# Re-timing of the shared-PSUM-bank schedule, the mask constants and the mask-transpose issue in a pipelined graph-attention plus layernorm kernel

A Trainium2 kernel in raw Bass, reviewed for correctness before it was run.

## The reference

~~~python
import numpy as np
import jax
import jax.numpy as jnp
def _softmax(x, axis=-1):
    return jax.nn.softmax(x, axis=axis)
def _gelu(x):
    return jax.nn.gelu(x, approximate=True)
def _silu(x):
    return jax.nn.silu(x)
def _sigmoid(x):
    return jax.nn.sigmoid(x)
def _layernorm(x, axis=-1, eps=1e-05):
    m = jnp.mean(x, axis=axis, keepdims=True)
    v = jnp.var(x, axis=axis, keepdims=True)
    return (x - m) / jnp.sqrt(v + eps)
def _scatter_add(tgt, idx, src, axis=0):
    return tgt.at[idx].add(src)
def _segment_sum(src, seg, n):
    return jax.ops.segment_sum(src, seg, n)
kernel_name = 'mk_adj_resnorm_d1_adj_r2_1f7e69'
def setup_inputs(seed: int=0):
    np.random.seed(seed)
    _w = jnp.asarray
    def _rec_inputs():
        import jax
        import jax.numpy as jnp
        _gk = jax.random.key(seed)
        x = -0.0001071 + 1.001 * jax.random.normal(jax.random.fold_in(_gk, 1), (8, 1500, 64), jnp.float32)
        _w = (1.0 + jnp.arange(1500, dtype=jnp.float32)) ** (-0.5)
        _w = _w / _w.mean()
        _pij = jnp.clip(0.0106667 * _w[:, None] * _w[None, :], 0.0, 1.0)
        _a = jax.random.uniform(jax.random.fold_in(_gk, 2), (8, 1500, 1500)) < _pij
        _af = _a.astype(jnp.float32)
        adj = _af
        return (x, adj)
    x, adj = _rec_inputs()
    def _L0_gnn_setup():
        import jax, jax.numpy as jnp
        import numpy as np
        B, N, F = (2, 1500, 64)
        H, OUT, ATT = (4, 16, 16)
        DENSITY = 0.01
        key = jax.random.key(seed)
        ks = jax.random.split(key, 6)
        h = jax.random.normal(ks[0], (B, N, F), dtype=jnp.float32)
        a = (jax.random.uniform(ks[1], (B, N, N)) < DENSITY).astype(jnp.float32)
        glorot = lambda k, shape: jax.random.uniform(k, shape, jnp.float32, -1.0, 1.0) * jnp.sqrt(6.0 / (shape[-2] + shape[-1]))
        kernel = glorot(ks[2], (H, F, OUT))
        attention_kernel = glorot(ks[3], (H, F, ATT))
        attention_kernel_2 = glorot(ks[4], (H, F, ATT))
        bias = jax.random.normal(ks[5], (1, 1, H, OUT), dtype=jnp.float32) * 0.01
        return {'h': h, 'a': a, 'kernel': kernel, 'attention_kernel': attention_kernel, 'attention_kernel_2': attention_kernel_2, 'bias': bias}
    _L0_gnn_all = _L0_gnn_setup()
    _L0_gnn_in = {k: v for k, v in _L0_gnn_all.items() if k in ('kernel', 'attention_kernel', 'attention_kernel_2', 'bias')}
    del _L0_gnn_all
    return {'x': x, 'adj': adj, 'L0_gnn_kernel': _L0_gnn_in['kernel'], 'L0_gnn_attention_kernel': _L0_gnn_in['attention_kernel'], 'L0_gnn_attention_kernel_2': _L0_gnn_in['attention_kernel_2'], 'L0_gnn_bias': _L0_gnn_in['bias']}
def reference(x, adj, L0_gnn_kernel, L0_gnn_attention_kernel, L0_gnn_attention_kernel_2, L0_gnn_bias):
    import jax
    import jax.numpy as jnp
    def _L0_gnn_ref(h, a, kernel, attention_kernel, attention_kernel_2, bias):
        import jax, jax.numpy as jnp
        import numpy as np
        B, N, F = (2, 1500, 64)
        H, OUT, ATT = (4, 16, 16)
        DENSITY = 0.01
        feats = jnp.einsum('bnf,hfo->bhno', h, kernel)
        f_self = jnp.einsum('bnf,hfd->hbnd', h, attention_kernel)
        f_other = jnp.einsum('bnf,hfd->hbdn', h, attention_kernel_2)
        a_h = a[None]
        scores = jnp.einsum('hbnd,hbdm->hbnm', f_self, f_other)
        masked = a_h * scores
        masked = jnp.where(masked >= 0, masked, 0.2 * masked)
        masked = masked / jnp.sqrt(jnp.float32(ATT))
        masked = masked + jnp.where(a_h == 0, jnp.float32(-1000000000.0), jnp.float32(0.0))
        attn = jax.nn.softmax(masked, axis=-1)
        attn = attn * jnp.where(a_h == 0, jnp.float32(0.0), jnp.float32(1.0))
        attn = jnp.transpose(attn, (1, 0, 2, 3))
        node_features = jnp.einsum('bhnm,bhmo->bhno', attn, feats)
        node_features = node_features + jnp.transpose(bias, (0, 2, 1, 3))
        node_features = jax.nn.relu(node_features)
        node_features = jnp.transpose(node_features, (0, 2, 1, 3))
        return node_features.reshape(-1, N, H * OUT)
    x = _layernorm(x + _L0_gnn_ref(x, adj, L0_gnn_kernel, L0_gnn_attention_kernel, L0_gnn_attention_kernel_2, L0_gnn_bias), axis=-1)
    return x
_drawn_inputs = setup_inputs
def setup_inputs(seed=0):
    import zlib
    import numpy as np
    out = dict(_drawn_inputs(seed))
    spreads = {}
    factors = {'L0_gnn_bias': 7.56}
    for name, (base, spread) in spreads.items():
        noise = np.random.default_rng([zlib.crc32(name.encode()), seed]).standard_normal(out[name].shape)
        drawn = base * np.exp(spread * noise) if base else spread * noise
        out[name] = jnp.asarray(drawn.astype(out[name].dtype))
    for name, factor in factors.items():
        out[name] = (out[name] * factor).astype(out[name].dtype)
    return out
~~~

## The kernel before

This version deadlocked:

~~~text
DeadlockException: Deadlock detected!
simulate(): machine quiescent with 54 timeline(s) still parked — deadlock:
  core 0 I-10044: parked on SemWait { wait: SyncWait { sync_type: semaphore, id: 113, ant_name: Some("scored"), wait_mode: sem_ge_imm, wait_value: Some(33), wait_reg: None }, receive_overhead_ns: 7 }
  core 0 I-10046: parked on DeviceAcquire { device: Engine { engine: DVE, component: WAIT_STAGE }, role: OTHER, parts: DeviceParts { mask: 65535, mode: 0 } }
  core 0 I-10048: parked on DeviceAcquire { device: Engine { engine: DVE, component: WAIT_STAGE }, role: OTHER, parts: DeviceParts { mask: 65535, mode: 0 } }
  core 0 I-10050: parked on DeviceAcquire { device: Engine { engine: DVE, component: WAIT_STAGE }, role: OTHER, parts: DeviceParts { mask: 65535, mode: 0 } }
  core 0 I-10052: parked on DeviceAcquire { device: Engine { engine: DVE, component: WAIT_STAGE }, role: OTHER, parts: DeviceParts { mask: 65535, mode: 0 } }
  core 0 I-10054: parked on DeviceAcquire { device: Engine { engine: DVE, component: WAIT_STAGE }, role: OTHER, parts: DeviceParts { mask: 65535, mode: 0 } }
  core 0 I-10056: parked on DeviceAcquire { device: Engine { engine: DVE, component: WAIT_STAGE }, role: OTHER, parts: DeviceParts { mask: 65535, mode: 0 } }
  core 0 I-10058: parked on DeviceAcquire { device: Engine { engine: DVE, component: WAIT_STAGE }, role: OTHER, parts: DeviceParts { mask: 65535, mode: 0 } }
[cut]
~~~

~~~python
from contextlib import ExitStack
import concourse.bass as bass
from concourse import mybir
F32 = mybir.dt.float32
BF16 = mybir.dt.bfloat16
I16 = mybir.dt.int16
I32 = mybir.dt.int32
ALU = mybir.AluOpType
ACT = mybir.ActivationFunctionType
AX_X = mybir.AxisListType.X
P = 128
B, N, F, H, D = 8, 1500, 64, 4, 16
NT = 12
NPAD = NT * P
TAIL = N - (NT - 1) * P
SJ = 4
NS = NT // SJ
W = SJ * P
WIDTH = (W, W, N - 2 * W)
HF = H * D
OW = 32
PAIRS = 2
SV = NT * PAIRS
VB = NS * SV
GB = NS * NT
BUFS = 3
PROBS = 4
BIG = 2.0 ** 100
GAIN = 4.0
LOW = 0.05
EPS = 1e-5
EDGE_BITS, NO_EDGE_BITS = 16512.0, -1152.0
FLOOR = 2.0 ** -100
SELF_PART = (0, 0, 1, 1, 0, 2)
OTHER_PART = (0, 1, 0, 1, 2, 0)
KR = D * len(SELF_PART)
SAFE = 60.0
ROOT_STEPS = 3
ROOT = 3 + 3 * ROOT_STEPS
NEWTON = NS + ROOT - 1
SPLITS = 6 * NS
MAXIMA = NT * H
PARTS = 7
CONSTS = 5
STACK_DMAS = 2 * len(SELF_PART)
TAIL_CUT = 80
EDGE_INCS = (16 * NS, 16 * NS, 16 * NS, 16 * (NS + 1))
TURNS = 16 * SJ
XT_ROUNDS = 2
PROJ_ROUNDS = XT_ROUNDS + NS
VALS_ROUNDS = PROJ_ROUNDS + 2
PREP_ROUNDS = VALS_ROUNDS + 2
ROUNDS = PREP_ROUNDS + NS
VALUES_LAG = 2
PREP_AT = [24, 27, 31, 33, 35, 40, 43, 56, 60]
OUT_AT = 5
NUMER_AT = 3
FINISH_AT = (None, 7, 8, 9, 10, 11, 12, 13, 21)
ROOT_AT = 25
_USES = [n for _, n in sorted([(v, n) for n, v in enumerate(PREP_AT)]
                              + [(SV * k + OUT_AT, -1 - k) for k in range(NS)])]
PREP_PLACE = [1 + _USES.index(k) for k in range(PREP_ROUNDS)]
OUT_PLACE = [1 + _USES.index(-1 - k) for k in range(NS)]
OUT_PLACE_LAST = [1, 2, 3]
def gat_layer(nc, x, adj, w_feat, w_self, w_other, bias, out):
    with ExitStack() as ctx:
        def sb(name, shape, dt):
            return ctx.enter_context(nc.sbuf_tensor(name, shape, dt))
        def sem(name):
            return ctx.enter_context(nc.semaphore(name))
        w_proj = sb("w_proj", [F, 2 * HF], F32)
        w_val = sb("w_val", [F, HF], F32)
        bias_rep = sb("bias_rep", [P, HF], F32)
        ident = sb("ident", [P, P], F32)
        head_sum = sb("head_sum", [P, OW], F32)
        x_sb = [sb(f"x_sb{p}", [P, NT, F], F32) for p in range(2)]
        xT = sb("xT", [F, NPAD], F32)
        proj = sb("proj", [P, NPAD], F32)
        rest = sb("rest", [P, NPAD], F32)
        parts = [sb(f"part{k}", [P, NPAD], BF16) for k in range(3)]
        self_st = [sb(f"self_st{p}", [KR + 3, H, NPAD], BF16) for p in range(2)]
        other_st = [sb(f"other_st{p}", [KR, H, NPAD], BF16) for p in range(2)]
        vals = [sb(f"vals{p}", [P, NT, H, OW], F32) for p in range(2)]
        edges = [sb(f"edges{j}", [P, N], F32) for j in range(SJ)]
        mask = [sb(f"mask{j}", [P, NPAD], BF16) for j in range(SJ)]
        maskT = [sb(f"maskT{k}", [P, NT, W], BF16) for k in range(2)]
        probs = sb("probs", [P, PROBS, H, W], F32)
        o_sb = sb("o_sb", [P, W], F32)
        den = sb("den", [P, SJ * H], F32)
        rden = sb("rden", [P, SJ * H], F32)
        ob = sb("ob", [P, SJ, HF], F32)
        yb = sb("yb", [P, SJ, HF], F32)
        sq = sb("sq", [P, SJ, HF], F32)
        mean = sb("mean", [P, SJ], F32)
        cent = [sb(f"cent{p}", [P, NT, HF], F32) for p in range(2)]
        var = sb("var", [P, NT], F32)
        rstd = sb("rstd", [P, NT], F32)
        nwt = sb("nwt", [P, NT], F32)
        norm = sb("norm", [P, P], F32)
        flag_f = sb("flag_f", [P, 2 * H + 4], F32)
        safe = [sb(f"safe{p}", [1, 1], I32) for p in range(2)]
        row_max = sb("row_max", [P, P], F32)
        row_tmp = sb("row_tmp", [P, P], F32)
        max_part = [sb(f"max_part{k}", [MAXIMA, P], BF16) for k in range(3)]
        shift_w = sb("shift_w", [KR + 3, P], BF16)
        parts_dram = nc.dram_tensor("parts_dram", (3, P, NPAD), BF16).ap()
        z = ctx.enter_context(nc.psum_tensor("z", [P, 2 * BUFS, 512], F32))
        numer = ctx.enter_context(nc.psum_tensor("numer", [P, 512], F32))
        misc = ctx.enter_context(nc.psum_tensor("misc", [P, 512], F32))
        weights_in = sem("weights_in")
        x_in = sem("x_in")
        edges_in = [sem(f"edges_in{j}") for j in range(SJ)]
        consts = sem("consts")
        misc_full = sem("misc_full")
        misc_free = sem("misc_free")
        splits = sem("splits")
        stacks_in = sem("stacks_in")
        mask_made = sem("mask_made")
        mask_in = sem("mask_in")
        scored = sem("scored")
        masked = sem("masked")
        lifted = sem("lifted")
        expd = sem("expd")
        pv_done = sem("pv_done")
        numer_free = sem("numer_free")
        resid = sem("resid")
        squared = sem("squared")
        epi = sem("epi")
        mean_ready = sem("mean_ready")
        centered = sem("centered")
        newton = sem("newton")
        rstd_ready = sem("rstd_ready")
        normed = sem("normed")
        pads = sem("pads")
        x_pads = sem("x_pads")
        mask_pads = sem("mask_pads")
        ident_ready = sem("ident_ready")
        vals_init = sem("vals_init")
        parts_out = sem("parts_out")
        flag = sem("flag")
        safe_ready = sem("safe_ready")
        big_adj_in = sem("big_adj_in")
        big_scored = sem("big_scored")
        big_read = sem("big_read")
        big_max = sem("big_max")
        big_turned = sem("big_turned")
        big_parts = sem("big_parts")
        shift_in = sem("shift_in")
        gate = sem("gate")
        stored = [sem(f"stored{p}") for p in range(2)]
        block = ctx.enter_context(nc.Block())
        def at(b, per, n):
            return b * per + n
        def use(b, n):
            return b * ROUNDS + (PREP_ROUNDS - 1 + n)
        def batches(eng, batch):
            batch(0, 0, first=True)
            with eng.Fori(0, B // 2 - 1) as i:
                batch(2 * i + 1, 1)
                batch(2 * i + 2, 0)
            batch(B - 1, 1, last=True)
        @block.sync
        def _(sp):
            def load_x(b, buf):
                sp.dma_start(x_sb[buf][:, 0:NT - 1, :],
                             x[b, 0:(NT - 1) * P, :].rearrange("(j p) f -> p j f", p=P)).then_inc(x_in, 16)
                sp.dma_start(x_sb[buf][0:TAIL, NT - 1, :], x[b, (NT - 1) * P:N, :]).then_inc(x_in, 16)
            def load_edges(b, st, j):
                r0 = (st * SJ + j) * P
                if r0 + P <= N:
                    sp.dma_start(edges[j][:, :], adj[b, r0:r0 + P, :]).then_inc(edges_in[j], 16)
                else:
                    sp.dma_start(edges[j][0:TAIL_CUT, :], adj[b, r0:r0 + TAIL_CUT, :]).then_inc(edges_in[j], 16)
                    sp.dma_start(edges[j][TAIL_CUT:TAIL, :], adj[b, r0 + TAIL_CUT:N, :]).then_inc(edges_in[j], 16)
            def turn(par, st, j):
                rows = P if (st * SJ + j + 1) * P <= N else 96
                sp.dma_start_transpose(maskT[(par + st) % 2][:, :, j * P:j * P + rows],
                                       mask[j][0:rows, :]).then_inc(mask_in, 16)
            def stack(buf, k, done, written):
                sp.wait_ge(splits, done + (NS, 4 * NS, 6 * NS)[k])
                sp.dma_start(parts_dram[k, :, :], parts[k][:, :]).then_inc(parts_out, 16)
                sp.wait_ge(parts_out, written + 16 * (k + 1))
                for g in range(len(SELF_PART)):
                    rows = slice(g * D, (g + 1) * D)
                    if SELF_PART[g] == k:
                        sp.dma_start(self_st[buf][rows, :, :],
                                     parts_dram[k, 0:HF, :].rearrange("(h d) n -> d h n", h=H)).then_inc(stacks_in, 16)
                    if OTHER_PART[g] == k:
                        sp.dma_start(other_st[buf][rows, :, :],
                                     parts_dram[k, HF:2 * HF, :].rearrange("(h d) n -> d h n", h=H)
                                     ).then_inc(stacks_in, 16)
            sp.sem_inc(stored[0], 32)
            sp.sem_inc(stored[1], 32)
            sp.wait_ge(x_pads, 2)
            load_x(0, 0)
            sp.dma_start(w_proj[:, 0:HF].rearrange("f (h d) -> f h d", h=H),
                         w_self.rearrange("h f d -> f h d")).then_inc(weights_in, 16)
            sp.dma_start(w_proj[:, HF:2 * HF].rearrange("f (h d) -> f h d", h=H),
                         w_other.rearrange("h f d -> f h d")).then_inc(weights_in, 16)
            sp.dma_start(w_val[:, :].rearrange("f (h d) -> f h d", h=H),
                         w_feat.rearrange("h f d -> f h d")).then_inc(weights_in, 16)
            sp.dma_start(bias_rep[:, :],
                         bias.rearrange("a b h d -> (a b) (h d)").broadcast_to([P, HF])).then_inc(weights_in, 16)
            for j in range(SJ):
                load_edges(0, 0, j)
            for k in range(3):
                stack(0, k, 0, 0)
            for j in range(SJ):
                sp.wait_ge(mask_made, j + 1)
                turn(0, 0, j)
                load_edges(0, 1, j)
            def large_scores(b, par):
                with sp.Fori(0, NT - 1) as t:
                    sp.wait_ge(big_read, at(b, MAXIMA, 2) + t * H)
                    sp.dma_start(rest[:, 0:N], adj[b, bass.ts(t, P), :]).then_inc(big_adj_in, 16)
                sp.wait_ge(big_read, at(b, MAXIMA, 2 + (NT - 1) * H))
                sp.dma_start(rest[0:TAIL, 0:N], adj[b, (NT - 1) * P:N, :]).then_inc(big_adj_in, 16)
                sp.wait_ge(big_parts, at(b, PARTS, PARTS))
                for k in range(3):
                    sp.dma_start(self_st[par][KR + k:KR + k + 1, :, :].rearrange("p h (j n) -> p (h j) n", n=P),
                                 max_part[k][:, :]).then_inc(shift_in, 16)
            def store(b, par):
                sp.wait_ge(normed, at(b, 1, 2))
                sp.sem_inc(gate, 1)
                sp.dma_start(out[b, 0:(NT - 1) * P, :].rearrange("(j p) f -> p j f", p=P),
                             cent[par][:, 0:NT - 1, :]).then_inc(stored[par], 16)
                sp.dma_start(out[b, (NT - 1) * P:N, :], cent[par][0:TAIL, NT - 1, :]).then_inc(stored[par], 16)
            def batch(b, par, first=False, last=False):
                sp.wait_ge(safe_ready, at(b, 1, 1))
                sp.sem_inc(gate, 1)
                small = sp.value_load(safe[par][0:1, 0:1], min_val=0, max_val=1)
                with sp.If(small == 0):
                    large_scores(b, par)
                with sp.Else():
                    sp.sem_inc(big_adj_in, 16 * NT)
                    sp.sem_inc(shift_in, 16 * 3)
                for st in range(NS):
                    if not (last and st == NS - 1):
                        for j in range(SJ):
                            sp.wait_ge(mask_made, at(b, NT, (st + 1) * SJ + j + 1))
                            if j == 0:
                                sp.wait_ge(masked, at(b, VB, st * SV))
                            sp.sem_inc(gate, 1)
                            turn(par, st + 1, j)
                            if st + 2 < NS:
                                load_edges(b, st + 2, j)
                            elif not last:
                                load_edges(b + 1, st + 2 - NS, j)
                    if st == 0 and not last:
                        sp.wait_ge(resid, at(b, NS, 1))
                        sp.sem_inc(gate, 1)
                        load_x(b + 1, 1 - par)
                    if st == 1 and not last:
                        for k in range(3):
                            stack(1 - par, k, at(b, SPLITS, SPLITS), at(b, 48, 48))
                if not first:
                    store(b - 1, 1 - par)
                if last:
                    store(b, par)
            batches(sp, batch)
            for p in range(2):
                sp.wait_ge(stored[p], 32 * (B // 2) + 32)
        @block.gpsimd
        def _(pool):
            pool.sem_inc(normed, 1)
            pool.memset(ident[:, :], 0.0).then_inc(consts, 1)
            pool.wait_ge(consts, 1)
            pool.affine_select(out=ident[:, :], in_=ident[:, :], compare_op=ALU.not_equal, fill=1.0, base=0,
                               pattern=[[-1, P]], channel_multiplier=1).then_inc(ident_ready, 1)
            for j in range(SJ):
                pool.memset(mask[j][:, N:NPAD].bitcast(I16), NO_EDGE_BITS).then_inc(mask_pads, 1)
            def make_mask(b, st, j):
                i = st * SJ + j
                rows = P if (i % NT + 1) * P <= N else TAIL
                per = EDGE_INCS[j]
                pool.wait_ge(edges_in[j], at(b, per, per + 16 if st == NS else
                                             per if st == NS - 1 else 16 * (st + 1)))
                if i >= SJ:
                    pool.wait_ge(mask_in, at(b, NS * TURNS, st * TURNS))
                pool.sem_inc(gate, 1)
                pool.tensor_scalar(mask[j][0:rows, 0:N].bitcast(I16), edges[j][0:rows, :],
                                   EDGE_BITS - NO_EDGE_BITS, NO_EDGE_BITS, ALU.mult, ALU.add).then_inc(mask_made, 1)
            pool.wait_ge(mask_pads, SJ)
            for j in range(SJ):
                make_mask(0, 0, j)
            pool.memset(head_sum[:, :], 1.0).then_inc(consts, 1)
            pool.wait_ge(consts, 2)
            pool.affine_select(out=head_sum[:, :], in_=head_sum[:, :], compare_op=ALU.is_ge, fill=0.0, base=0,
                               pattern=[[-D, OW]], channel_multiplier=1).then_inc(consts, 1)
            pool.wait_ge(consts, 3)
            pool.affine_select(out=head_sum[:, :], in_=head_sum[:, :], compare_op=ALU.is_ge, fill=0.0, base=D - 1,
                               pattern=[[D, OW]], channel_multiplier=-1).then_inc(consts, 1)
            pool.memset(shift_w[:, :], 1.0).then_inc(consts, 1)
            def split(k, n):
                cols = slice((k % NS) * W, (k % NS + 1) * W)
                step = k // NS
                if k >= NS:
                    pool.wait_ge(splits, n + k - NS + 1)
                if step in (0, 3, 5):
                    src, dst = ((proj, parts[0]), None, None, (rest, parts[1]), None, (rest, parts[2]))[step]
                    pool.sem_inc(gate, 1)
                    pool.tensor_scalar(dst[:, cols], src[:, cols], 1.0, 0.0, ALU.mult, ALU.add).then_inc(splits, 1)
                elif step == 1:
                    pool.tensor_tensor(rest[:, cols], proj[:, cols], parts[0][:, cols],
                                       ALU.subtract).then_inc(splits, 1)
                elif step == 4:
                    pool.tensor_tensor(rest[:, cols], rest[:, cols], parts[1][:, cols],
                                       ALU.subtract).then_inc(splits, 1)
                else:
                    pool.tensor_tensor(proj[:, cols], proj[:, cols], proj[:, cols], ALU.mult).then_inc(splits, 1)
            def center(b, par, st):
                buf = par if st >= 0 else 1 - par
                rows = cent[buf][:, st % NS * SJ:(st % NS + 1) * SJ, :]
                pool.wait_ge(mean_ready, at(b, NS, st + 1))
                if st == 0:
                    pool.wait_ge(stored[par], (b - par) * 16 + 32)
                pool.tensor_tensor(rows, yb[:, :, :], mean[:, :].unsqueeze(2).broadcast_to([P, SJ, HF]),
                                   ALU.subtract).then_inc(centered, 1)
                pool.wait_ge(centered, at(b, NS, st + 1))
                pool.tensor_tensor(sq[:, :, :], rows, rows, ALU.mult).then_inc(squared, 1)
            def scale_rows(b, par):
                pool.wait_ge(rstd_ready, at(b, 1, 1))
                pool.tensor_tensor(cent[par][:, :, :], cent[par][:, :, :],
                                   rstd[:, :].unsqueeze(2).broadcast_to([P, NT, HF]), ALU.mult).then_inc(normed, 1)
            def batch(b, par, first=False, last=False):
                for st in range(NS):
                    if not (last and st == NS - 1):
                        for j in range(SJ):
                            make_mask(b, st + 1, j)
                    if st == 0:
                        if not first:
                            center(b, par, -1)
                    elif st == 1:
                        if not last:
                            pool.wait_ge(parts_out, at(b, 48, 48))
                            for k in range(SPLITS):
                                if k < NS:
                                    pool.wait_ge(misc_free, use(b, PREP_PLACE[XT_ROUNDS + k]) + 1)
                                if k == 2 * NS:
                                    center(b, par, 0)
                                split(k, at(b, SPLITS, SPLITS))
                        else:
                            center(b, par, 0)
                    else:
                        if not first:
                            scale_rows(b - 1, 1 - par)
                        center(b, par, 1)
            batches(pool, batch)
            center(B, 0, -1)
            scale_rows(B - 1, 1)
        @block.tensor
        def _(pe):
            def xT_round(buf, r, n):
                pe.wait_ge(misc_free, n)
                for k in range(3):
                    j = 6 * r + 2 * k
                    m = nc.tensor.transpose(misc[:, k * P:(k + 1) * P],
                                            x_sb[buf][:, j:j + 2, :].rearrange("p j f -> p (j f)"), ident[:, :])
                m.then_inc(misc_full, 1)
            def proj_round(r, n):
                pe.wait_ge(misc_free, n)
                nc.tensor.matmul(misc[:, 0:W], w_proj[:, :], xT[:, r * W:(r + 1) * W],
                                 start=True, stop=True).then_inc(misc_full, 1)
            def vals_round(r, n):
                pe.wait_ge(misc_free, n)
                for c in range(8 * r, min(8 * r + 8, NT)):
                    m = nc.tensor.matmul(misc[:, (c - 8 * r) * HF:(c - 8 * r + 1) * HF], xT[:, c * P:(c + 1) * P],
                                         w_val[:, :], start=True, stop=True)
                m.then_inc(misc_full, 1)
            def norms_round(r, n, split_done):
                pe.wait_ge(misc_free, n)
                if r == 0:
                    pe.wait_ge(splits, split_done - 3 * NS)
                    for k in range(NS):
                        m = nc.tensor.matmul(misc[k * OW:(k + 1) * OW, 0:W], head_sum[:, :],
                                             proj[:, k * W:(k + 1) * W], start=True, stop=True,
                                             skip_group_check=True)
                else:
                    m = nc.tensor.transpose(misc[:, 0:P], norm[:, :], ident[:, :])
                m.then_inc(misc_full, 1)
            def prep_round(buf, r, n, split_done):
                if r < XT_ROUNDS:
                    xT_round(buf, r, n)
                elif r < PROJ_ROUNDS:
                    proj_round(r - XT_ROUNDS, n)
                elif r < VALS_ROUNDS:
                    vals_round(r - PROJ_ROUNDS, n)
                else:
                    norms_round(r - VALS_ROUNDS, n, split_done)
            def out_round(n):
                pe.wait_ge(misc_free, n)
                for j in range(SJ):
                    m = nc.tensor.transpose(misc[:, j * P:(j + 1) * P], o_sb[:, j * P:(j + 1) * P], ident[:, :])
                m.then_inc(misc_full, 1)
            pe.wait_ge(ident_ready, 1)
            pe.wait_ge(x_in, 32)
            for r in range(PREP_ROUNDS):
                if r == XT_ROUNDS:
                    pe.wait_ge(weights_in, 64)
                if r == VALS_ROUNDS:
                    pe.wait_ge(consts, CONSTS)
                    pe.wait_ge(pads, 3)
                prep_round(0, r, r + 1, SPLITS)
            def scores(v, par, i, start):
                st, c, h = v // SV, v // PAIRS % NT, v % PAIRS * 2 + i
                return nc.tensor.matmul(z[:, v % BUFS * 2 + i, 0:WIDTH[st]], other_st[par][0:KR, h, c * P:(c + 1) * P],
                                        self_st[par][0:KR, h, st * W:st * W + WIDTH[st]], start=start, stop=not start,
                                        skip_group_check=True)
            def score(v, b, par):
                pe.wait_ge(expd, at(b, VB, v + 1))
                scores(v, par, 0, True)
                scores(v, par, 1, True).then_inc(scored, 1)
            def lift(v, b, par, large):
                pe.wait_ge(masked, at(b, VB, v + 1))
                for i in range(2):
                    m = scores(v, par, i, False)
                    if large:
                        st, h = v // SV, v % PAIRS * 2 + i
                        m = nc.tensor.matmul(z[:, v % BUFS * 2 + i, 0:WIDTH[st]], shift_w[KR:KR + 3, :],
                                             self_st[par][KR:KR + 3, h, st * W:st * W + WIDTH[st]],
                                             start=False, stop=True, skip_group_check=True)
                m.then_inc(lifted, 1)
            def values(g, b, par):
                st, c = g // NT, g % NT
                pe.wait_ge(expd, at(b, VB, PAIRS * (g + 1) + BUFS))
                if c == 0:
                    pe.wait_ge(numer_free, at(b, NS, st + 1))
                for h in range(H):
                    m = nc.tensor.matmul(numer[h * OW:(h + 1) * OW, 0:WIDTH[st]], vals[par][:, c, h, :],
                                         probs[:, g % PROBS, h, 0:WIDTH[st]], start=c == 0, stop=c == NT - 1,
                                         skip_group_check=True)
                m.then_inc(pv_done, 1)
            def large_tile(b, par, t, t_read):
                for h in range(H):
                    pe.wait_ge(big_read, at(b, MAXIMA, h + 1) + t_read)
                    for k in range(NS):
                        m = nc.tensor.matmul(z[:, 3 * (h % 2) + k, 0:W],
                                             self_st[par][0:KR, h, bass.ts(t, P)],
                                             other_st[par][0:KR, h, k * W:(k + 1) * W], start=True, stop=True,
                                             skip_group_check=True)
                    m.then_inc(big_scored, 1)
            def large_scores(b, par):
                pe.wait_ge(expd, at(b, VB, BUFS))
                pe.sem_inc(gate, 1)
                with pe.Fori(0, NT) as t:
                    large_tile(b, par, t, t * H)
                pe.wait_ge(big_parts, at(b, PARTS, 3))
                nc.tensor.transpose(z[:, 0, 0:P], row_max[:, :], ident[:, :]).then_inc(big_turned, 1)
                pe.wait_ge(big_parts, at(b, PARTS, PARTS))
            def pairs(b, par, first, last, large):
                for v in range(VB):
                    score(v, b, par)
                    if v == 1 and not first:
                        values(GB - 1, b - 1, 1 - par)
                    if v >= 1:
                        lift(v - 1, b, par, large)
                    g = v // PAIRS - VALUES_LAG
                    if v % PAIRS == 0 and g >= 0:
                        values(g, b, par)
                    if v in PREP_AT and not last:
                        n = PREP_AT.index(v)
                        if n == 0:
                            pe.wait_ge(x_in, at(b, 32, 64))
                        prep_round(1 - par, n, use(b, PREP_PLACE[n]), at(b, SPLITS, 2 * SPLITS))
                    if v % SV == OUT_AT and not (first and v == OUT_AT):
                        k = v // SV
                        pe.wait_ge(numer_free, at(b, NS, k + 1))
                        out_round(use(b, (OUT_PLACE_LAST if last else OUT_PLACE)[k]))
                values(GB - 2, b, par)
                lift(VB - 1, b, par, large)
            def batch(b, par, first=False, last=False):
                pe.wait_ge(stacks_in, at(b, 16 * STACK_DMAS, 16 * STACK_DMAS))
                pe.wait_ge(safe_ready, at(b, 1, 1))
                pe.sem_inc(gate, 1)
                small = pe.value_load(safe[par][0:1, 0:1], min_val=0, max_val=1)
                with pe.If(small == 0):
                    large_scores(b, par)
                    pe.wait_ge(shift_in, at(b, 16 * 3, 16 * 3))
                    pairs(b, par, first, last, large=True)
                with pe.Else():
                    pe.sem_inc(big_scored, MAXIMA)
                    pe.sem_inc(big_turned, 1)
                    pairs(b, par, first, last, large=False)
            batches(pe, batch)
            values(GB - 1, B - 1, 1)
            pe.wait_ge(numer_free, at(B, NS, 1))
            out_round(use(B - 1, NS + 1))
        @block.scalar
        def _(act):
            act.sem_inc(expd, BUFS)
            act.sem_inc(misc_free, 1)
            act.sem_inc(numer_free, 1)
            def take(buf, r, n):
                act.wait_ge(misc_full, n)
                if r < XT_ROUNDS:
                    for k in range(2):
                        m = nc.scalar.copy(
                            xT[:, 6 * P * r:6 * P * (r + 1)].rearrange("f (j k n) -> f j k n", k=2, n=P)[:, :, k, :],
                            misc[k * F:(k + 1) * F, 0:3 * P].rearrange("f (j n) -> f j n", n=P))
                    m.then_inc(misc_free, 1)
                elif r < PROJ_ROUNDS:
                    s0 = (r - XT_ROUNDS) * W
                    nc.scalar.copy(proj[:, s0:s0 + W], misc[:, 0:W]).then_inc(misc_free, 1)
                else:
                    c0 = 8 * (r - PROJ_ROUNDS)
                    c1 = min(c0 + 8, NT)
                    nc.scalar.copy(vals[buf][:, c0:c1, :, 0:D],
                                   misc[:, 0:(c1 - c0) * HF].rearrange("p (c h d) -> p c h d", c=c1 - c0, h=H)
                                   ).then_inc(misc_free, 1)
            def numer_out(b, st):
                act.wait_ge(pv_done, at(b, GB, (st + 1) * NT + PROBS))
                nc.scalar.copy(o_sb[:, :], numer[:, 0:W]).then_inc(numer_free, 1)
            for r in range(VALS_ROUNDS):
                if r == PROJ_ROUNDS:
                    act.wait_ge(vals_init, 4)
                take(0, r, r + 1)
            def batch(b, par, first=False, last=False):
                for v in range(VB):
                    st, g = v // SV, v // PAIRS
                    act.wait_ge(lifted, at(b, VB, v + 1))
                    if v % PAIRS == 0:
                        act.wait_ge(pv_done, at(b, GB, g + 1))
                    nc.scalar.activation(probs[:, g % PROBS, v % PAIRS * 2:v % PAIRS * 2 + 2, 0:WIDTH[st]],
                                         z[:, v % BUFS * 2:v % BUFS * 2 + 2, 0:WIDTH[st]], ACT.Exp, scale=LOW
                                         ).then_inc(expd, 1)
                    if v % SV == NUMER_AT - 2 and not (first and st == 0):
                        numer_out(b, st - 1)
                    if v + 1 in PREP_AT[:VALS_ROUNDS] and not last:
                        n = PREP_AT.index(v + 1)
                        take(1 - par, n, use(b, PREP_PLACE[n]))
            batches(act, batch)
            numer_out(B, -1)
        @block.vector
        def _(dve):
            dve.sem_inc(resid, 1)
            dve.sem_inc(big_read, 2)
            dve.sem_inc(pv_done, PROBS)
            for p in range(2):
                dve.memset(x_sb[p][64:P, NT - 1, :], 0.0).then_inc(x_pads, 1)
            for p in range(2):
                dve.memset(vals[p][:, :, :, :], 0.0).then_inc(vals_init, 1)
                dve.wait_ge(vals_init, 2 * p + 1)
                dve.memset(vals[p][:, :, :, D:D + 1], 1.0).then_inc(vals_init, 1)
            for m in (norm, row_max, row_tmp):
                dve.memset(m[:, :], 0.0).then_inc(pads, 1)
            def split(k):
                cols = slice((k % NS) * W, (k % NS + 1) * W)
                step = k // NS
                if k >= NS:
                    dve.wait_ge(splits, k - NS + 1)
                if step in (0, 3, 5):
                    src, dst = ((proj, parts[0]), None, None, (rest, parts[1]), None, (rest, parts[2]))[step]
                    if step == 0:
                        dve.wait_ge(misc_free, XT_ROUNDS + k + 2)
                    nc.vector.tensor_copy(dst[:, cols], src[:, cols]).then_inc(splits, 1)
                elif step == 1:
                    nc.vector.tensor_tensor(rest[:, cols], proj[:, cols], parts[0][:, cols],
                                            ALU.subtract).then_inc(splits, 1)
                elif step == 4:
                    nc.vector.tensor_tensor(rest[:, cols], rest[:, cols], parts[1][:, cols],
                                            ALU.subtract).then_inc(splits, 1)
                else:
                    nc.vector.tensor_tensor(proj[:, cols], proj[:, cols], proj[:, cols], ALU.mult).then_inc(splits, 1)
            def norms(buf, r, n, flags):
                dve.wait_ge(misc_full, n)
                if r == 0:
                    nc.vector.reduce_max(norm[0:NS * OW, 0:1], misc[0:NS * OW, 0:W], axis=AX_X).then_inc(misc_free, 1)
                else:
                    nc.vector.reduce_max(flag_f[0:1, 0:2 * H],
                                         misc[0:1, 0:NS * OW].rearrange("p (k c) -> p c k", c=OW)[:, 0:2 * H, :],
                                         axis=AX_X).then_inc(misc_free, 1)
                    dve.wait_ge(misc_free, n + 1)
                    nc.vector.reduce_max(flag_f[0:1, 2 * H:2 * H + 2],
                                         flag_f[0:1, 0:2 * H].rearrange("p (k h) -> p k h", h=H),
                                         axis=AX_X).then_inc(flag, 1)
                    dve.wait_ge(flag, flags + 1)
                    nc.vector.tensor_tensor(flag_f[0:1, 2 * H + 2:2 * H + 3], flag_f[0:1, 2 * H:2 * H + 1],
                                            flag_f[0:1, 2 * H + 1:2 * H + 2], ALU.mult).then_inc(flag, 1)
                    dve.wait_ge(flag, flags + 2)
                    nc.vector.tensor_scalar(flag_f[0:1, 2 * H + 3:2 * H + 4], flag_f[0:1, 2 * H + 2:2 * H + 3],
                                            1.0 / 16, SAFE * SAFE, ALU.mult, ALU.is_le).then_inc(flag, 1)
                    dve.wait_ge(flag, flags + 3)
                    nc.vector.tensor_copy(safe[buf][0:1, 0:1], flag_f[0:1, 2 * H + 3:2 * H + 4]).then_inc(safe_ready, 1)
            def large_tile(b, t, rows, steps, adj_in):
                dve.wait_ge(big_adj_in, at(b, 16 * NT, 16) + adj_in)
                nc.vector.tensor_scalar(rest[0:rows, 0:N], rest[0:rows, 0:N], -1.0, BIG,
                                        ALU.add, ALU.mult).then_inc(big_max, 1)
                for h in range(H):
                    dve.wait_ge(big_max, at(b, MAXIMA + NT, h + 1) + steps * (H + 1))
                    dve.wait_ge(big_scored, at(b, MAXIMA, h + 1) + steps * H)
                    for k in range(NS):
                        m = nc.vector.tensor_tensor(proj[0:rows, k * W:k * W + WIDTH[k]],
                                                    z[0:rows, 3 * (h % 2) + k, 0:WIDTH[k]],
                                                    rest[0:rows, k * W:k * W + WIDTH[k]], ALU.add)
                    m.then_inc(big_read, 1)
                    dve.wait_ge(big_read, at(b, MAXIMA, h + 3) + steps * H)
                    nc.vector.reduce_max(row_max[0:rows, bass.ds(h * NT + t, 1)], proj[0:rows, 0:N],
                                         axis=AX_X).then_inc(big_max, 1)
            def large_scores(b):
                with dve.Fori(0, NT - 1) as t:
                    large_tile(b, t, P, t, t * 16)
                large_tile(b, NT - 1, TAIL, NT - 1, 16 * (NT - 1))
                mx, tmp = row_max[:, 0:MAXIMA], row_tmp[:, 0:MAXIMA]
                dve.wait_ge(big_max, at(b, MAXIMA + NT, MAXIMA + NT))
                nc.vector.tensor_scalar(tmp, mx, -BIG / 1024, None, ALU.is_gt).then_inc(big_parts, 1)
                dve.wait_ge(big_parts, at(b, PARTS, 1))
                nc.vector.scalar_tensor_tensor(tmp, mx, -1.0, tmp, ALU.mult, ALU.mult).then_inc(big_parts, 1)
                dve.wait_ge(big_parts, at(b, PARTS, 2))
                nc.vector.scalar_tensor_tensor(mx, tmp, 1.0 + GAIN, tmp, ALU.mult, ALU.min).then_inc(big_parts, 1)
                dve.wait_ge(big_turned, at(b, 1, 1))
                turned, left = z[0:MAXIMA, 0, 0:P], row_tmp[0:MAXIMA, 0:P]
                nc.vector.tensor_copy(max_part[0][:, :], turned).then_inc(big_parts, 1)
                dve.wait_ge(big_parts, at(b, PARTS, 4))
                nc.vector.tensor_tensor(left, turned, max_part[0][:, :], ALU.subtract).then_inc(big_parts, 1)
                dve.wait_ge(big_parts, at(b, PARTS, 5))
                nc.vector.tensor_copy(max_part[1][:, :], left).then_inc(big_parts, 1)
                dve.wait_ge(big_parts, at(b, PARTS, 6))
                nc.vector.tensor_tensor(max_part[2][:, :], left, max_part[1][:, :],
                                        ALU.subtract).then_inc(big_parts, 1)
            def relu_mask(v, b, par):
                st, c = v // SV, v // PAIRS % NT
                banks = z[:, v % BUFS * 2:v % BUFS * 2 + 2, 0:WIDTH[st]]
                if v % SV == 0:
                    dve.wait_ge(mask_in, at(b, NS * TURNS, (st + 1) * TURNS))
                dve.wait_ge(scored, at(b, VB, v + 1))
                nc.vector.scalar_tensor_tensor(
                    banks, banks, FLOOR,
                    maskT[(par + st) % 2][:, c, 0:WIDTH[st]].unsqueeze(1).broadcast_to([P, 2, WIDTH[st]]),
                    ALU.max, ALU.mult).then_inc(masked, 1)
            def finish(step, st, b, par, misc_n):
                buf, t0 = par if st >= 0 else 1 - par, st % NS * SJ
                summed = misc[:, 0:SJ * P].rearrange("p (j c) -> p j c", c=OW)
                if step == 1:
                    dve.wait_ge(misc_full, misc_n)
                    nc.vector.tensor_scalar(den[:, :], summed[:, :, D], 1e-30, None, ALU.max).then_inc(epi, 1)
                elif step == 2:
                    dve.wait_ge(epi, at(b, 4 * NS, 4 * st + 1))
                    nc.vector.reciprocal(rden[:, :], den[:, :]).then_inc(epi, 1)
                elif step == 3:
                    dve.wait_ge(epi, at(b, 4 * NS, 4 * st + 2))
                    nc.vector.tensor_tensor(ob[:, :, :].rearrange("p j (h d) -> p (j h) d", d=D),
                                            summed[:, :, 0:D],
                                            rden[:, :].unsqueeze(2).broadcast_to([P, SJ * H, D]),
                                            ALU.mult).then_inc(misc_free, 1)
                elif step == 4:
                    dve.wait_ge(misc_free, misc_n + 1)
                    nc.vector.tensor_tensor(ob[:, :, :], ob[:, :, :],
                                            bias_rep[:, :].unsqueeze(1).broadcast_to([P, SJ, HF]),
                                            ALU.add).then_inc(epi, 1)
                elif step == 5:
                    dve.wait_ge(epi, at(b, 4 * NS, 4 * st + 3))
                    nc.vector.scalar_tensor_tensor(yb[:, :, :], ob[:, :, :], 0.0,
                                                   x_sb[buf][:, t0:t0 + SJ, :], ALU.max,
                                                   ALU.add).then_inc(resid, 1)
                elif step == 6:
                    dve.wait_ge(resid, at(b, NS, st + 2))
                    nc.vector.reduce_sum(mean[:, :], yb[:, :, :], axis=AX_X).then_inc(epi, 1)
                elif step == 7:
                    dve.wait_ge(epi, at(b, 4 * NS, 4 * st + 4))
                    nc.vector.tensor_scalar(mean[:, :], mean[:, :], 1.0 / HF, None,
                                            ALU.mult).then_inc(mean_ready, 1)
                elif step == 8:
                    dve.wait_ge(squared, at(b, NS, st + 1))
                    nc.vector.reduce_sum(var[:, t0:t0 + SJ], sq[:, :, :], axis=AX_X).then_inc(newton, 1)
            def inverse_root(step, b):
                v, y, t = var[:, :], rstd[:, :], nwt[:, :]
                dve.wait_ge(newton, at(b, NEWTON, NS + step))
                if step == 0:
                    nc.vector.tensor_scalar(v, v, 1.0 / HF, EPS, ALU.mult, ALU.add).then_inc(newton, 1)
                elif step == 1:
                    nc.vector.tensor_scalar(t.bitcast(I32), v.bitcast(I32), 1, None,
                                            ALU.logical_shift_right).then_inc(newton, 1)
                elif step == 2:
                    dve.wait_ge(normed, at(b, 1, 1))
                    nc.vector.tensor_scalar(y.bitcast(I32), t.bitcast(I32), -1.0, float(0x5F3759DF),
                                            ALU.mult, ALU.add).then_inc(newton, 1)
                elif step % 3 == 0:
                    nc.vector.tensor_tensor(t, y, y, ALU.mult).then_inc(newton, 1)
                elif step % 3 == 1:
                    nc.vector.scalar_tensor_tensor(t, t, -0.5, v, ALU.mult, ALU.mult).then_inc(newton, 1)
                else:
                    nc.vector.scalar_tensor_tensor(y, t, 1.5, y, ALU.add, ALU.mult
                                                   ).then_inc(rstd_ready if step == ROOT - 1 else newton, 1)
            for k in range(SPLITS):
                split(k)
            for r in range(2):
                norms(0, r, VALS_ROUNDS + r + 1, 0)
            def batch(b, par, first=False, last=False):
                dve.wait_ge(safe_ready, at(b, 1, 1))
                dve.sem_inc(gate, 1)
                small = dve.value_load(safe[par][0:1, 0:1], min_val=0, max_val=1)
                with dve.If(small == 0):
                    large_scores(b)
                with dve.Else():
                    dve.sem_inc(big_read, MAXIMA)
                    dve.sem_inc(big_max, MAXIMA + NT)
                    dve.sem_inc(big_parts, PARTS)
                for v in range(VB):
                    relu_mask(v, b, par)
                    if v - 1 in PREP_AT[VALS_ROUNDS:] and not last:
                        n = PREP_AT.index(v - 1)
                        norms(1 - par, n - VALS_ROUNDS, use(b, PREP_PLACE[n]), at(b, 3, 3))
                    k = v // SV
                    if v % SV in FINISH_AT and not (first and k == 0):
                        finish(FINISH_AT.index(v % SV), k - 1, b, par,
                               use(b, (OUT_PLACE_LAST if last else OUT_PLACE)[k]))
                    if v - ROOT_AT in range(0, 2 * ROOT, 2) and not first:
                        inverse_root((v - ROOT_AT) // 2, b - 1)
            batches(dve, batch)
            for step in range(1, len(FINISH_AT)):
                finish(step, -1, B, 0, use(B - 1, NS + 1))
            for step in range(ROOT):
                inverse_root(step, B - 1)
_INS = ["x", "adj", "L0_gnn_kernel", "L0_gnn_attention_kernel", "L0_gnn_attention_kernel_2", "L0_gnn_bias"]
def kernel(**inputs):
    import numpy as _np
    import concourse.bacc as _bacc
    from concourse import mybir as _mybir
    from concourse.bass_utils import run_bass_kernel_spmd as _run
    nc = _bacc.Bacc("TRN2", target_bir_lowering=False, num_devices=1)
    arrays, args = {}, []
    for name in _INS:
        a = _np.ascontiguousarray(inputs[name])
        arrays[f"in_{name}"] = a
        args.append(nc.dram_tensor(f"in_{name}", a.shape, _mybir.dt.from_np(a.dtype), kind="ExternalInput").ap())
    out = nc.dram_tensor("out", (B, N, F), F32, kind="ExternalOutput").ap()
    gat_layer(nc, *args, out)
    r = _run(nc, [arrays], core_ids=[0])
    return r.results[0]["out"]
~~~

## The change

The kernel computes eight batches of four-head graph attention with residual and layernorm. Score tiles are masked in PSUM and lifted by a second matmul, while the next batch's projections share one PSUM bank with the output transposes. The change moves the preparation rounds and the inverse-root steps to slots where the bank and `var` are free. It transposes full 128-row masks for the next batch's first stripe, makes the non-edge value -2^90 with a floor of 2^-40, and has SP wait for the free mask buffer before the finished mask.

~~~diff
--- before.py
+++ after.py
@@ -28,10 +28,10 @@
 BIG = 2.0 ** 100
 GAIN = 4.0
 LOW = 0.05
 EPS = 1e-5
-EDGE_BITS, NO_EDGE_BITS = 16512.0, -1152.0
-FLOOR = 2.0 ** -100
+EDGE_BITS, NO_EDGE_BITS = 16512.0, -4992.0
+FLOOR = 2.0 ** -40
 SELF_PART = (0, 0, 1, 1, 0, 2)
 OTHER_PART = (0, 1, 0, 1, 2, 0)
 KR = D * len(SELF_PART)
 SAFE = 60.0
@@ -51,13 +51,13 @@
 VALS_ROUNDS = PROJ_ROUNDS + 2
 PREP_ROUNDS = VALS_ROUNDS + 2
 ROUNDS = PREP_ROUNDS + NS
 VALUES_LAG = 2
-PREP_AT = [24, 27, 31, 33, 35, 40, 43, 56, 60]
+PREP_AT = [16, 20, 35, 37, 39, 41, 43, 58, 62]
 OUT_AT = 5
 NUMER_AT = 3
 FINISH_AT = (None, 7, 8, 9, 10, 11, 12, 13, 21)
-ROOT_AT = 25
+ROOT_AT = 22
 _USES = [n for _, n in sorted([(v, n) for n, v in enumerate(PREP_AT)]
                               + [(SV * k + OUT_AT, -1 - k) for k in range(NS)])]
 PREP_PLACE = [1 + _USES.index(k) for k in range(PREP_ROUNDS)]
 OUT_PLACE = [1 + _USES.index(-1 - k) for k in range(NS)]
@@ -172,9 +172,9 @@
                 else:
                     sp.dma_start(edges[j][0:TAIL_CUT, :], adj[b, r0:r0 + TAIL_CUT, :]).then_inc(edges_in[j], 16)
                     sp.dma_start(edges[j][TAIL_CUT:TAIL, :], adj[b, r0 + TAIL_CUT:N, :]).then_inc(edges_in[j], 16)
             def turn(par, st, j):
-                rows = P if (st * SJ + j + 1) * P <= N else 96
+                rows = P if (st % NS * SJ + j + 1) * P <= N else 96
                 sp.dma_start_transpose(maskT[(par + st) % 2][:, :, j * P:j * P + rows],
                                        mask[j][0:rows, :]).then_inc(mask_in, 16)
             def stack(buf, k, done, written):
                 sp.wait_ge(splits, done + (NS, 4 * NS, 6 * NS)[k])
@@ -236,11 +236,12 @@
                     sp.sem_inc(shift_in, 16 * 3)
                 for st in range(NS):
                     if not (last and st == NS - 1):
                         for j in range(SJ):
-                            sp.wait_ge(mask_made, at(b, NT, (st + 1) * SJ + j + 1))
                             if j == 0:
                                 sp.wait_ge(masked, at(b, VB, st * SV))
+                                sp.sem_inc(gate, 1)
+                            sp.wait_ge(mask_made, at(b, NT, (st + 1) * SJ + j + 1))
                             sp.sem_inc(gate, 1)
                             turn(par, st + 1, j)
                             if st + 2 < NS:
                                 load_edges(b, st + 2, j)
~~~

## The check

The check is the build for the chip, then a run in the instruction-level simulator with its race detector on. The run must end, and the outputs must be finite and agree with the reference within bounds. The ways it can end:

A. it passes
B. a data race: two accesses to the same memory (SBUF, PSUM or DRAM) that nothing orders, a PSUM bank conflict among them
C. a semaphore race: a wait that different increments can meet, or an increment or clear that is not ordered with a wait and can change what the wait sees
D. deadlock or hang: instructions wait on each other for ever, whether the build finds the cycle, the simulator stops, or the run times out
E. NaN or inf turns up in an output or on the way
F. wrong values: finite, but they differ from the reference by more than the check allows
G. a read of memory that was never written or still holds another tile's data, or an access out of bounds
H. the build refuses the kernel: no space, an operand or instruction that the hardware rules do not allow, or a check of the builder such as low-precision accumulation
I. the chip stops the program with an error

## The review, before the run

**`misc` bank order (the old deadlock).** The previous `PREP_AT` put a round at PE step 31. The output transpose of step 29 is only released by `finish` step 3 at DVE step 33, and DVE needs scores 32 and 33 first. That is the cycle behind the parked `scored >= 33`.

The new order of uses is out 5, P0 16, P1 20, out 29, P2 to P6 at 35, 37, 39, 41, 43, out 53, P7 58, P8 62.
- Output transposes are released at DVE 9, 33 and 57. The next PE uses are 16, 35 and 58, all later than the scores DVE needs.
- ACT's `take` runs at ACT step `PREP_AT[n]-1`, whose `exp` needs the lift in PE step `PREP_AT[n]`, ahead of that round. No cycle.
- `norms` runs at DVE 59 and 63. P8 at PE 62 needs DVE 59. Fine.

**`misc` counts.** `use(b,n) = 12b+8+n`.
- Nine initial rounds leave `misc_free` at 10, and P0 of batch 0 waits for 10.
- P8 of batch 0 is use 20, and the output of batch 1 is 21.
- The last batch uses 93, 94, 95, then 96.

**Earlier P0.** It waits `x_in >= 32b+64`. SP issues that load after `resid >= 3b+1`, reached at DVE step 11 of the same batch (in batch 0 already by DVE's opening `sem_inc`). Neither SP nor DVE needs PE step 16 for this.

**`var` and `newton`.** Twelve root steps now sit at 22, 24, …, 44. The third variance arrives at 21, and the next batch's first variance overwrites `var` at 45. Step 10, the last reader, is at 42. With 25 it would have been at 45, after that overwrite. The per-batch count is 3+11 = 14 and matches `NEWTON`. Step 2's `normed` wait is met in the previous batch.

**Pool chain.** DVE 45 waits for `squared` from `center(b, par, 0)`, which sits behind splits 0 to 5. Those need ACT takes up to step 38, and `mean_ready` comes at DVE 37. P7 needs nine splits. SP's `stack` follows the stripe-2 turns that DVE 48 needs, so blocking there is harmless. DVE 69 needs the pool's stripe-3 masks, whose edges were loaded before `stack`, and `rstd_ready` from DVE 44.

**Mask buffers.** `turn` now uses `st % NS`, so stripe 3 moves 128 rows. The tail moves 96 rows, and only 476 columns are read. `maskT` reuse is ordered by `masked >= 72b+24st`. Swapping it with `mask_made` changes no requirement. `mask` reuse waits for all four turns (64 per stripe, 192 per batch). A later turn cannot start until the pool has seen the previous group complete, so increments do not mix. `edges_in` gives 48, or 64 for j=3.

**Other buffers.**
- `z` banks: score, mask, lift, exp chained by `scored`, `masked`, `lifted`, `expd`. The lift accumulates on DVE-written data whose bits the first matmul left set, the behaviour the Trainium skill's "PSUM — Partial Sum Buffer" page describes.
- `numer` and `o_sb`: ordered by `numer_free` and `pv_done`.
- `yb`, `mean`: the `squared` wait at slot 21 precedes the next stripe's writes; `sq`: Pool's next write waits for a later `mean_ready`.
- `cent`: `stored[par]` of 32+16(b-par) matches the stores issued. The final wait of 160 is 32+4·32.
- `parts` and `parts_dram`: `parts_out`, then `stacks_in` through PE and the splits.

**Numerics.** 21504-4992 = 16512 = 0x4080 = 4.0 in bf16. -4992 = 0xEC80 = -2^90. Non-edges become at most -2^50, so exp gives 0. Scores of tens stay far from overflow. Edges give 5s or s, times 0.05, which is the reference's 0.25s or 0.05s. The floor adds only 2^-38. Norm products should stay well inside `SAFE`, so the large-score branch is not taken. Stale columns 476 to 511 of `numer` are finite and feed only unstored rows.

**Least trust.** The batch-to-batch handover inside the `Fori` loops deserves least trust, because the previous run stopped in batch 0. The pool's mixed `center`/`split` order is the tightest part of it. The counts above close it.

A 0.77, B 0.06, C 0.02, D 0.06, E 0.02, F 0.04, G 0.01, H 0.01, I 0.01

Forecast: A

## The result

The version passed the check. It also gave the right result on a Trainium2 chip.

## Why

**The bank `misc`, where the earlier try stopped.** The parked wait is `scored` ≥ 33. `relu_mask` waits for `at(b, VB, v + 1)`, so this is batch 0, v = 32.

In PE's code, step 31 runs `score(31)`, `lift(30)`, then the preparation round that the old `PREP_AT` placed at 31. `score(32)` comes after that. The round's `misc_free` wait is `use(0, 5)` = 13. The output transpose at step 29 is use 12, and `finish` step 3 frees it at v % 24 = 9, which is v = 33. In DVE's code that follows `relu_mask(32)` and `relu_mask(33)`. So PE waits in step 31 for DVE's step 33, while DVE waits in step 32 for PE's `score(32)`. The printed list is cut, so PE's side is read from the code.

The new list keeps the order of uses (out 5, two rounds, out 29, five rounds, out 53, two rounds) and moves the steps. After out 29 the next round is at 35, and after out 53 it is at 58. `finish` frees the bank at DVE 33 and 57, which, of PE's work, need only what PE issues before those two rounds. A round at 30, 31 or 32 would close the cycle again.

**ACT's copies out of `misc`.** The copy runs after the `exp` of step `PREP_AT[n] - 1`. That `exp` needs a lift which PE issues in step `PREP_AT[n]`, before the round.

**`var` and `newton`.** The third variance arrives at slot 21 and `ROOT_AT = 22` puts the twelve steps at 22 to 44. The last reader of `var` is step 10, at 42. The next batch's first variance overwrites four columns at 45. With 25, step 10 fell on 45, and `finish` stands before `inverse_root` in the loop body, so the last iteration would have used another batch's variance for those columns. The `newton` increment of that `finish` would also have counted towards step 11's wait. Not run: the earlier version stopped in batch 0, where the root steps are skipped.

**Rows in `turn`.** SP passes `st + 1`, which is 3 for the next batch's first stripe. The old `(st * SJ + j + 1) * P` is then at least 1664, above 1500, so all four transposes would have moved 96 rows. Columns 96 to 127 of each block in `maskT` would have kept old data. `st % NS` gives 128. The real tail still moves 96 rows, and the 476 columns read end at row 92 of it. The old form was not run that far.

**Mask reuse.** Inside `batch`, the transposes into `maskT` follow both `masked` ≥ 72b + 24st and the finished mask. Both waits still stand before `turn`, so the swap removes no order. `gate` is never waited on.

**Mask numbers.** 21504 − 4992 = 16512 = 0x4080, which is 4.0 in bf16; −4992 = 0xEC80 is −2^90. A non-edge is at most −2^50, and `exp` gives 0. An edge gives 5s or s (plus 2^-38), and `LOW` = 0.05 makes 0.25s or 0.05s, as in the reference. The old pair, −2^120 and 2^-100, reached the overflow limit for a score of 256.

**Not settled.** The changes were not run one at a time, so only the deadlock has a run behind it. Neither the value of `safe` nor any run of the large-score branch is shown. Why the order of SP's two waits was changed cannot be told from the results.

## On a chip

The chip run also gave the right result, so for these inputs the usual question is answered: the lift adds onto data that VectorE wrote into PSUM, which works because the first matmul leaves the `has_written` bits set, as the Trainium skill's "PSUM — Partial Sum Buffer" page states. Nothing shown covers other inputs on the chip, among them any that would enter the large-score branch.

## The review in hindsight

The forecast was right. The deciding step was "The output transpose of step 29 is only released by `finish` step 3 at DVE step 33, and DVE needs scores 32 and 33 first." It explained the parked wait with counted slots and then tested every new round against the same rule.

The `var` count was also sound: "Step 10, the last reader, is at 42. With 25 it would have been at 45, after that overwrite." It did not add that `newton` would have been miscounted at that slot too.

One step rests on less: "Norm products should stay well inside `SAFE`, so the large-score branch is not taken." No number was given. The weight range and the 64 features allow an estimate: each component has variance near 1.6, so a squared norm averages about 26. The product over 16 is then far below 3600, with room for the larger rows.

## What to carry to other kernels

When two kinds of work share one PSUM bank in turns, list the uses in order, find the loop step of the engine that frees each one, and check that this step needs nothing the waiting engine issues later. Moving a round by a few steps can make or break that, even when the order of uses and all semaphore counts stay the same. When steps of one batch run inside the next batch's loop, find the slot of the last read and of the first overwrite, settle equal slots by code order, and look for the wait or explicit drain that orders the two, since code order between two VectorE compute instructions is not enough. When a stripe index runs past the batch, test every size computed from it at the wrapped value.
